# A change to a kernel

A Trainium2 kernel in raw Bass. Each change is traced through the code before it is run; then its result is given, and at the end why.

## The inputs

From the reference program:

~~~python
kernel_name = 'mk_gnn_preln_d2_gnn_r64_388e84'
~~~

The reference program's inputs, by name, type and shape:

~~~text
x: float32 [50000, 256]
src: int32 [12500]
dst: int32 [12500]
edge_attr_64: float32 [12500, 64]
edge_weight: float32 [12500]
L0_gnn_ln_g: float32 [256]
L0_gnn_ln_b: float32 [256]
L0_gnn_Wq: float32 [256, 256]
L0_gnn_bq: float32 [256]
L0_gnn_Wk: float32 [256, 256]
L0_gnn_bk: float32 [256]
L0_gnn_Wv: float32 [256, 256]
L0_gnn_bv: float32 [256]
L0_gnn_Wo: float32 [256, 256]
L0_gnn_bo: float32 [256]
L0_gnn_Wdk: float32 [256, 64]
L0_gnn_bdk: float32 [256]
L0_gnn_Wdv: float32 [256, 64]
L0_gnn_bdv: float32 [256]
L1_gnn_W: float32 [256, 256]
L1_gnn_b: float32 [256]
L1_gnn_W1: float32 [256, 256]
L1_gnn_b1: float32 [256]
L1_gnn_W2: float32 [256, 256]
L1_gnn_b2: float32 [256]
~~~

## The kernel

This version passes the check below. Parts that the changes do not touch are left out, as marked.

~~~python
from contextlib import ExitStack
import concourse.bass as bass
import numpy as np
from concourse import mybir
P = 128
D = 256
R = 64
N = 50000
E = 12500
KC = D // P
EC = -(-E // P)
ET = E - (EC - 1) * P
G = 4
GN = G * P
NG = -(-N // GN)
GT = (N - (NG - 1) * GN) // G
COLS = NG * G
ROWS = NG * GN
assert ROWS - N >= P
MESSAGE_STEPS = 7
PAIR_STEPS = 5
NODE_STEPS = 11
EP = EC // 2
AHEAD = 5
HOT_FIRST, HOT_LOOPS = 48, 80
HOT_STEP = 6
LOADS_AT = 72
CUTOFF = 5.0
EPS = 1e-5
PI = 3.14159265358979
# ... lines 31 to 34 left out
ALU = mybir.AluOpType
ACT = mybir.ActivationFunctionType
class Step:
    def __init__(self, off, reg=None, unroll=1):
        self.off, self.reg, self.unroll = off, reg, unroll
    def back(self, n):
        return Step(self.off - n, self.reg, self.unroll)
    def within(self, count):
        return self.reg is not None or 0 <= self.off < count
    def past(self, n):
        return self.reg is not None or self.off >= n
    def value(self, add=0, times=1):
        if self.reg is None:
            return (self.off + add) * times
        return self.reg * (self.unroll * times) + (self.off + add) * times
    def slot(self, ring):
        return self.off % ring
    def pair(self):
        return self.off // 2 % 2
    def turns(self, ring, times=16, add=1):
        if self.reg is None:
            return times * (self.off // ring + add)
        return self.reg * (times * (self.unroll // ring)) + times * (self.off // ring + add)
def run_steps(eng, count, depth, unroll, warm, body, start=0, head=None):
    first = -(-(depth + warm) // unroll)
    last = (count - 1) // unroll
    for s in range(start, first * unroll):
        body(Step(s))
    if head is not None:
        eng.addr_align(256, offset=head, max_nops=0)
    with eng.Fori(first, last) as reg:
        for u in range(unroll):
            body(Step(u, reg, unroll))
    for s in range(last * unroll, count + depth):
        body(Step(s))
def build(nc, x, ends, dst, src, edge_attr, edge_weight, columns, qkv_t, qkv_b, wo_in, wd_in, w_in, w1_in, w2_in,
          bo, b2, out):
    ctx = ExitStack()
    with ctx:
        def sb(name, shape, dt=F32):
            return ctx.enter_context(nc.sbuf_tensor(name, shape, dt))
        def ring(name, n, shape, dt=F32):
            return [sb(f"{name}{i}", shape, dt) for i in range(n)]
        def sem(name):
            return ctx.enter_context(nc.semaphore(name))
        def sems(name, n):
            return [sem(f"{name}_{i}") for i in range(n)]
        sums0 = nc.dram_tensor("sums0_dram", (ROWS + P, D), F32).ap()
        sums1 = nc.dram_tensor("sums1_dram", (ROWS + P, D), F32).ap()
        keys = nc.dram_tensor("keys_dram", (EC * P,), F32).ap()
        bank = ctx.enter_context(nc.psum_tensor("bank", [P, 8, 512], F32))
        identity = sb("identity", [P, P])
        before = sb("before", [P, 2 * P])
# ... lines 88 to 90 left out
        half_pi = sb("half_pi", [P, 1])
# ... lines 92 to 94 left out
        def place(taken, shape, dt=F32):
# ... lines 96 to 101 left out
            assert taken[0] <= EC * D
            view = room[0:shape[0], at0:at0 + words]
            if dt != F32:
                view = view.bitcast(dt)
# ... lines 106 to 110 left out
        def temp(shape, dt=F32):
            return place(early, shape, dt)
        wq_t = temp([P, KC, 3 * D])
        qkv_w = sb("qkv_w", [P, KC, 3 * D])
        wo_t = sb("wo_t", [P, KC, D])
        w_t = temp([P, KC, D])
# ... lines 117 to 122 left out
        b01_col = sb("b01_col", [P, KC])
        rows = temp([1, 3 * D])
        first_row = temp([P, P])
        e_dst = temp([EC, P], I32)
        src_f = sb("src_f", [P, EC])
        dst_f = sb("dst_f", [P, EC])
        ew_f = sb("ew_f", [P, EC])
        node_i = sb("node_i", [P, EC, 2], I32)
        e_key = temp([EC, P], I32)
        e_keyf = temp([EC, P])
        key_i = temp([P, EC, 2], I32)
        key_j = temp([P, EC, 2], I32)
        pkey = temp([P, EC])
        ckey = sb("ckey", [P, EC, 2])
        part_f = sb("part_f", [P, 1])
        valid = sb("valid", [P, EC])
        edge_no = temp([P, EC], I32)
        away = temp([P, EC])
        turns_i = temp([P, EC], I32)
        cut = sb("cut", [P, EC])
        off_d = sb("off_d", [P, EC])
        off_s = sb("off_s", [P, EC])
        norm = sb("norm", [P, EC])
        dump_f = sb("dump_f", [P, 2])
        dump_i = sb("dump_i", [P, 2], I32)
        iota_c = sb("iota_c", [P, COLS], F16)
        iota_p = temp([P, P], F16)
        iota_i = temp([P, COLS], I32)
        deg1 = temp([P, COLS])
        root = temp([P, COLS])
        turn = temp([P, COLS])
        some = temp([P, COLS])
        dinv = sb("dinv", [P, COLS])
        dinv2 = sb("dinv2", [P, COLS])
        hot_p = [temp([P, P]) for _ in range(4)]
        hot_c = [temp([P, COLS]) for _ in range(4)]
        s_ldw, s_rows, s_ends, s_ew, s_qkv = sem("s_ldw"), sem("s_rows"), sem("s_ends"), sem("s_ew"), sem("s_qkv")
        s_const, s_dve, s_pre_pe = sem("s_const"), sem("s_dve"), sem("s_pre_pe")
        s_fill, s_fill1, s_key, s_keys = sem("s_fill"), sem("s_fill1"), sem("s_key"), sem("s_keys")
        s_hot, s_hotmm, s_pass = sem("s_hot"), sem("s_hotmm"), sem("s_pass")
        s_fillrow, s_tab_sb, s_cos, s_zero = sem("s_fillrow"), sem("s_tab_sb"), sem("s_cos"), sem("s_zero")
        s_deg, s_rsq = sem("s_deg"), sem("s_rsq")
        s_turned, s_ready = sem("s_turned"), sem("s_ready")
        CG = ring("cg_", 3, [P, G, 2 * D])
        fill_b, fill_0 = CG[0][:, 0:2, :], CG[0][:, 2:4, :]
        rows_b = fill_b.rearrange("p a d -> p (a d)")
        rows_0 = fill_0.rearrange("p a d -> p (a d)")
        XS = [CG[1][:, i // 2, i % 2 * D:(i % 2 + 1) * D] for i in range(4)]
        G2 = [CG[2][:, i, :].rearrange("p (a d) -> p a d", a=2) for i in range(4)]
        Z2 = ring("z2_", 2, [P, 2, D])
# ... lines 173 to 177 left out
        VE = ring("ve_", 2, [P, 4, 2, 1])
        RS = ring("rs_", 2, [P, 3, 2, 1])
        nbz = ring("nbz_", 2, [P, 2, 2])
        zT = ring("zT_", 2, [P, 2 * KC, P])
        DS = ring("ds_", 2, [P, 2 * D])
        KD = ring("kd_", 2, [P, D])
# ... lines 184 to 188 left out
        EQ = [ring(f"eq{i}_", 2, [P, (i + 1) * P]) for i in range(2)]
        MSG = ring("msg_", 2, [P, D])
        ST = ring("stt_", 2, [P, 2, KC, P])
        UB4 = sb("ub4", [P, 4, D])
        UB = [UB4[:, i, :] for i in range(4)]
# ... lines 194 to 198 left out
        (m_st1, m_mv1, m_nm1, m_ve1, m_h, m_st2, m_mv2, m_ve, m_rs, m_nb, m_z, m_keep, m_T, m_zT, m_D, m_kv, m_q,
         m_ds, m_kd, m_at, m_sa, m_aa, m_eq, m_cnt, m_fst, m_idx, m_msg, m_S, m_ST, m_U, m_UB) = [
            sem("m_" + n) for n in ("st1 mv1 nm1 ve1 h st2 mv2 ve rs nb z keep T zT D kv q ds kd at sa aa eq cnt fst "
                                    "idx msg S ST U UB").split()]
        m_sc = sem("m_sc")
        def halved(t, i):
            return t[:, 2 * i:2 * i + 2, :].rearrange("p a d -> p (a d)").rearrange("p (a d) -> p a d", a=4)
# ... lines 206 to 214 left out
        EN = ring("en_", 2, [P, 2, 2 * P])
        sidx2 = ring("sidx2_", 4, [P, 2], I32)
        row_k = ring("row_k_", 2, [P, 2 * P])
        HT = ring("ht_", 2, [P, 2 * P])
# ... lines 219 to 222 left out
        fst2 = ring("fst2_", 4, [P, 2])
        n_row, n_key, n_c0, n_sc = sems("n_row", 2), sems("n_key", 2), sems("n_c0", 2), sem("n_sc")
        (n_x1, n_st, n_mv, n_ve, n_rs, n_nb, n_h, n_eq, n_cnt, n_en, n_fst, n_idx, n_U, n_UB, n_ht, n_look,
         n_sel, n_norm) = [sem("n_" + n) for n in "x1 st mv ve rs nb h eq cnt en fst idx U UB ht look sel norm".split()]
        def part(width):
            return place(late, [P, width])
        X = [part(G * D) for _ in range(4)]
        X1 = [part(G * D) for _ in range(8)]
        H = [part(G * D) for _ in range(2)]
        H1 = [part(G * D) for _ in range(2)]
        AG = [part(G * D) for _ in range(2)]
# ... lines 234 to 236 left out
        OUT = rooms[0:2]
# ... lines 238 to 242 left out
        (g_st, g_mv, g_ve, g_rs, g_rsd, g_nb, g_h, g_xh, g_h1, g_ag, g_T, g_hT, g_m1, g_rT, g_m2, g_fin) = [
            sem("g_" + n) for n in "st mv ve rs rsd nb h xh h1 ag T hT m1 rT m2 fin".split()]
        s_end2 = sem("s_end2")
        b2_rows = sb("b2_rows", [P, G * D])
        s_b2, g_bits, g_seed = sem("s_b2"), sem("g_bits"), sem("g_seed")
        def pass_on(eng, *waits):
            for s, v in waits:
                eng.wait_ge(s, v)
            if not all(isinstance(v, int) for _, v in waits):
                eng.sem_inc(s_pass)
        def group(t, k, parts=P):
            return t[bass.ds(k.value(0, GN), parts * G), :].rearrange("(p j) d -> p (j d)", j=G)
        def parts_of(k):
            return GT if k.reg is None and k.off == NG - 1 else P
        def last_pairs(messages2, nodes):
            for i in range(AHEAD):
                nodes(Step(i))
                if EP + 1 + i < EP + PAIR_STEPS:
                    messages2(Step(EP + 1 + i))
        block = ctx.enter_context(nc.Block())
        @block.sync
        def _(sp):
            sp.dma_start(rows_b, bo.rearrange("(a d) -> a d", a=1).broadcast_to([P, G * D])).then_inc(s_fillrow, 16)
            sp.dma_start(node_i[:, :, :], ends).then_inc(s_ends, 16)
            sp.dma_start(ew_f[:, :], edge_weight).then_inc(s_ew, 16)
            sp.dma_start(e_dst[:, :], dst.rearrange("(c p) -> c p", p=P)).then_inc(s_rows, 16)
            LATER = 4
            def load_edges(s):
                k = s
                q = k.slot(2)
                if k.within(EP):
                    if k.past(2):
                        pass_on(sp, (m_D, k.value(-1, 2)))
                    sp.dma_start(aT[q][0:R, :], edge_attr[:, bass.ds(k.value(0, 2 * P), 2 * P)]
                                 ).then_inc(m_attr[q], 16)
                    if k.past(2):
                        pass_on(sp, (m_eq, k.value(-1)))
                    sp.dma_start(row_d[q][:, :],
                                 dst[bass.ds(k.value(0, 2 * P), 2 * P)].rearrange("(a e) -> a e", a=1)
                                 .broadcast_to([P, 2 * P])).then_inc(m_row[q], 16)
                k = s.back(LATER)
                if k.within(EP):
                    for i in range(2):
                        sp.dma_start(sums1[bass.ds(k.value(0, 2 * GN) + i * GN, GN), :]
                                     .rearrange("(p j) d -> p (j d)", j=G), rows_0).then_inc(s_fill1, 16)
            assert NG == EC == 2 * EP
            for k in range(2):
                load_edges(Step(k))
            sp.wait_ge(s_fillrow, 16)
            for i in range(NG):
                if i in (LOADS_AT, LOADS_AT + 12):
                    load_edges(Step(2 + (i - LOADS_AT) // 12))
                sp.dma_start(group(sums0, Step(i)), rows_b).then_inc(s_fill, 16)
            sp.dma_start(sums0[ROWS:ROWS + P, :], rows_b[:, 0:D]).then_inc(s_fill, 16)
            sp.wait_ge(s_key, 1)
            sp.dma_start(keys.rearrange("(c p) -> c p", p=P), e_keyf[:, :]).then_inc(s_keys, 16)
            sp.wait_ge(s_zero, 1)
            sp.dma_start(sums1[ROWS:ROWS + P, :], rows_0[:, 0:D]).then_inc(s_fill1, 16)
            run_steps(sp, EP, LATER, 2, 2, load_edges, start=LATER)
            def load_src(s):
                k = s
                if k.within(EP):
# ... lines 305 to 308 left out
                    sp.dma_start(row_k[k.slot(2)][:, :],
                                 keys[bass.ds(k.value(0, 2 * P), 2 * P)].rearrange("(a e) -> a e", a=1)
                                 .broadcast_to([P, 2 * P])).then_inc(n_key[k.slot(2)], 16)
                    if k.past(2):
                        pass_on(sp, (n_eq, k.value(-1)))
                    sp.dma_start(row_s[k.slot(2)][:, :],
                                 src[bass.ds(k.value(0, 2 * P), 2 * P)].rearrange("(a e) -> a e", a=1)
                                 .broadcast_to([P, 2 * P])).then_inc(n_row[k.slot(2)], 16)
            run_steps(sp, EP, 0, 4, 4, load_src)
            sp.wait_ge(s_end2, 1)
            STORE = NODE_STEPS + 1
# ... lines 320 to 343 left out
        def _(pool):
            c = [0]
            def link(ins):
                c[0] += 1
                ins.then_inc(s_const, 1)
                pool.wait_ge(s_const, c[0])
            link(pool.iota(iota_i[:, :], [[1, COLS]], base=0, channel_multiplier=0))
            link(pool.memset(ones[:, :], 1.0))
            link(pool.affine_select(out=identity[:, :], in_=ones[:, :], compare_op=ALU.is_equal, fill=0.0,
                                    base=0, pattern=[[-1, P]], channel_multiplier=1))
            link(pool.memset(minus_half[:, :], -0.5))
            link(pool.iota(edge_no[:, :], [[P, EC]], base=0, channel_multiplier=1))
            link(pool.iota(dump_i[:, :], [[ROWS - N, 2]], base=N, channel_multiplier=1))
            link(pool.memset(before[:, 0:P], 1.0))
            link(pool.affine_select(out=lower, in_=ones[:, :], compare_op=ALU.is_gt, fill=0.0,
                                    base=0, pattern=[[-1, P]], channel_multiplier=1))
            last_node = pool.to_reg(N - 1)
            last_row = pool.to_reg(ROWS + P - 1)
            def inv_sqrt(var, to, ready, done, k):
                width = var.shape[1]
                pool.wait_ge(ready, k.value(1))
                pool.tensor_tensor(to, var, minus_half[:, 0:width].rearrange("p (a b) -> p a b", b=1),
                                   ALU.pow).then_inc(done, 1)
            def scatter_add(sums, idx, rows, done):
                pool.indirect_dma_start(sums, bass.IndirectOffsetOnAxis(idx, 0), rows, None,
                                        bounds_check=last_row, compute_op=ALU.add).then_inc(done, 16)
            def gather(to, table, idx, bound, done):
                pool.indirect_dma_start(to, None, table, bass.IndirectOffsetOnAxis(idx, 0), bounds_check=bound,
                                        oob_is_err=True).then_inc(done, 16)
            def gather_x(p):
                if p >= 2:
                    pool.wait_ge(m_h, p - 1)
                for k in (2 * p, 2 * p + 1):
                    gather(XS[k % 4], x, node_i[:, k, 1:2], last_node, m_x[p % 2])
                    gather(kept[:, k, :], x, node_i[:, k, 0:1], last_node, m_x[p % 2])
            def messages(p):
                if p < EP:
                    gather_x(p)
                k = p - 7
                if 0 <= k < EP:
                    pool.wait_ge(m_UB, k + 1)
                    pool.wait_ge(m_idx, k + 1)
                    if k >= 1:
                        pool.wait_ge(m_sc, 32 * k)
                    else:
                        pool.wait_ge(s_fill, 16 * (NG + 1))
                    for i in range(2):
                        scatter_add(sums0, sidx[:, 2 * k + i:2 * k + i + 1], UB[2 * (k % 2) + i], m_sc)
                k = p - 2
                if 0 <= k < EP:
                    if k >= 2:
                        pool.wait_ge(m_keep, k - 1)
                        pool.wait_ge(m_z, 2 * k - 2)
                    pool.wait_ge(m_ve, k + 1)
                    pool.tensor_tensor(RS[k % 2][:, :, :, :].rearrange("p a b c -> p (a b) c"),
                                       VE[k % 2][:, 1:4, :, :].rearrange("p a b c -> p (a b) c"),
                                       minus_half[:, 0:6].rearrange("p (a b) -> p a b", b=1), ALU.pow).then_inc(m_rs, 1)
            pool.wait_ge(s_ends, 16)
            for p in range(EP + MESSAGE_STEPS):
                messages(p)
            pool.wait_ge(m_sc, 16 * EC)
            def messages2(s):
                p = s.off
                if p < EP:
                    if p >= 2:
                        pool.wait_ge(n_x1, p - 1)
                    for i in range(2):
                        gather(C0[p % 2][:, i, :], sums0, node_i[:, 2 * p + i, 0:1], last_row, n_c0[p % 2])
                k = p - 1
                if 0 <= k < EP:
                    inv_sqrt(ve[k % 2][:, :, :], rs[k % 2][:, :, :], n_ve, n_rs, s.back(1))
                k = p - 5
                if 0 <= k < EP:
                    pool.wait_ge(n_UB, k + 1)
                    pool.wait_ge(n_idx, k + 1)
                    if k >= 1:
                        pool.wait_ge(n_sc, 32 * k)
                    else:
                        pool.wait_ge(s_fill1, 16 * (NG + 1))
                    for i in range(2):
                        scatter_add(sums1, sidx2[k % 4][:, i:i + 1], UB[2 * (k % 2) + i], n_sc)
            for p in range(EP + 1):
                messages2(Step(p))
            def nodes(s):
                k = s.back(2)
# ... lines 429 to 437 left out
                if k.within(NG + 4):
                    if k.reg is None and k.off > NG + 1:
                        pool.wait_ge(g_h1, k.value(-5))
                    inv_sqrt(b_ve[k.slot(2)][:, :, :], b_rs[k.slot(2)][:, :, :], g_ve, g_rs, k)
# ... lines 442 to 444 left out
        def _(dve):
            c = [0]
            def link(ins):
                c[0] += 1
                ins.then_inc(s_dve, 1)
                dve.wait_ge(s_dve, c[0])
            link(dve.memset(half_pi[:, :], PI / 2))
            dve.wait_ge(s_const, 1)
            link(dve.tensor_copy(iota_c[:, :], iota_i[:, :]))
            link(dve.tensor_copy(iota_p[:, :], iota_i[:, 0:P]))
            dve.wait_ge(s_ends, 16)
            link(dve.tensor_scalar(key_j[:, :, 1], node_i[:, :, 1], 2, P - 1, ALU.logical_shift_right,
                                   ALU.bitwise_and))
            link(dve.tensor_copy(pkey[:, :], key_j[:, :, 1]))
            link(dve.tensor_scalar(key_i[:, :, :], node_i[:, :, :], 9, 2, ALU.logical_shift_right,
                                   ALU.logical_shift_left))
            link(dve.tensor_scalar(key_j[:, :, :], node_i[:, :, :], G - 1, None, ALU.bitwise_and))
            link(dve.tensor_tensor(ckey[:, :, :], key_i[:, :, :], key_j[:, :, :], ALU.add))
            dve.wait_ge(s_ew, 16)
            def col(t, k, *i):
                return t[(slice(None), bass.ds(k.value(0), 1), *i)]
            def hot(k):
                q = k.slot(4)
                if k.past(4):
                    dve.wait_ge(s_hotmm, k.value(-3))
                dve.tensor_scalar(hot_p[q][:, :], iota_p[:, :], col(pkey, k), col(ew_f, k), ALU.is_equal, ALU.mult)
                dve.tensor_scalar(hot_c[q][:, :], iota_c[:, :], col(ckey, k, 1), None, ALU.is_equal).then_inc(s_hot, 1)
            def cosine():
                link(dve.tensor_scalar(away[:, :], ew_f[:, :], -1.0, None, ALU.mult))
                link(dve.tensor_tensor(away[:, :], away[:, :], ew_f[:, :], ALU.max))
                link(dve.tensor_scalar(cut[:, :], away[:, :], PI / CUTOFF, None, ALU.mult))
                link(dve.tensor_scalar(turns_i[:, :], cut[:, :], 0.5 / PI, None, ALU.mult))
                link(dve.tensor_copy(away[:, :], turns_i[:, :]))
                link(dve.scalar_tensor_tensor(cut[:, :], away[:, :], -2 * PI, cut[:, :], ALU.mult, ALU.add))
                link(dve.tensor_scalar(away[:, :], cut[:, :], -1.0, None, ALU.mult))
                link(dve.tensor_tensor(cut[:, :], cut[:, :], away[:, :], ALU.max))
                link(dve.tensor_scalar(away[:, :], cut[:, :], -1.0, 2 * PI, ALU.mult, ALU.add))
                link(dve.tensor_tensor(cut[:, :], cut[:, :], away[:, :], ALU.min))
                dve.tensor_scalar(cut[:, :], cut[:, :], 0.0, PI, ALU.max, ALU.min).then_inc(s_cos, 1)
            def edges():
                dve.wait_ge(s_const, 8)
                link(dve.tensor_copy(dump_f[:, :], dump_i[:, :]))
                link(dve.tensor_scalar(part_f[:, :], dump_f[:, 0:1], float(-N), None, ALU.add))
                link(dve.tensor_copy(dst_f[:, :], node_i[:, :, 0]))
                link(dve.tensor_copy(src_f[:, :], node_i[:, :, 1]))
                link(dve.tensor_scalar(valid[:, :], edge_no[:, :], float(E), None, ALU.is_lt))
                for t, ends_f in ((off_d, dst_f), (off_s, src_f)):
                    for i in range(2):
                        link(dve.tensor_scalar(t[:, :].rearrange("p (c a) -> p c a", a=2)[:, :, i],
                                               ends_f[:, :].rearrange("p (c a) -> p c a", a=2)[:, :, i],
                                               dump_f[:, i:i + 1], None, ALU.subtract))
                    link(dve.tensor_tensor(t[:, :], t[:, :], valid[:, :], ALU.mult))
                dve.wait_ge(s_rows, 16)
                link(dve.tensor_scalar(e_key[:, :], e_dst[:, :], 2, P - 1, ALU.logical_shift_right, ALU.bitwise_and))
                dve.tensor_copy(e_keyf[:, :], e_key[:, :]).then_inc(s_key, 1)
                dve.wait_ge(s_cos, 2)
                link(dve.tensor_scalar(cut[:, :], cut[:, :], 0.5, 0.5, ALU.mult, ALU.add))
                link(dve.tensor_scalar(away[:, :], ew_f[:, :], CUTOFF, None, ALU.is_lt))
                link(dve.tensor_tensor(cut[:, :], cut[:, :], away[:, :], ALU.mult))
                link(dve.tensor_tensor(cut[:, :], cut[:, :], valid[:, :], ALU.mult))
            def weights():
                dve.wait_ge(s_pre_pe, 1)
                for i, w in enumerate((0, 512)):
                    wide = min(512, 3 * D - w)
                    for c in range(KC):
                        link(dve.tensor_tensor(qkv_w[:, c, w:w + wide], qkv_w[:, c, w:w + wide], bank[:, i, 0:wide],
                                               ALU.subtract))
                link(dve.tensor_tensor(qkv_w[0:1, 0, 0:2 * D], rows[:, 0:2 * D], bank[0:1, 4, :], ALU.add))
                link(dve.tensor_tensor(qkv_w[0:1, 0, 2 * D:3 * D], rows[:, 2 * D:3 * D], bank[0:1, 5, 0:D], ALU.add))
                dve.wait_ge(s_pre_pe, 2)
                link(dve.tensor_copy(w01[:, :, :].rearrange("p k d -> p (k d)"), bank[:, 3, :]))
                dve.tensor_tensor(b01_col[:, :], b1_col, bank[:, 2, 0:KC], ALU.add).then_inc(s_ready, 1)
            def degrees():
                dve.wait_ge(s_hotmm, EC)
                link(dve.tensor_scalar(deg1[:, :], bank[:, 6, 0:COLS], 1.0, None, ALU.add))
                link(dve.tensor_scalar(some[:, :], deg1[:, :], 0.0, None, ALU.is_gt))
                dve.tensor_scalar(deg1[:, :], deg1[:, :], 1e-30, None, ALU.max).then_inc(s_deg, 1)
            def inverse_roots():
                dve.wait_ge(s_rsq, 1)
                link(dve.reciprocal(root[:, :], root[:, :]))
                link(dve.tensor_tensor(turn[:, :], root[:, :], root[:, :], ALU.mult))
                link(dve.tensor_tensor(turn[:, :], turn[:, :], deg1[:, :], ALU.mult))
                link(dve.tensor_scalar(turn[:, :], turn[:, :], -0.5, 1.5, ALU.mult, ALU.add))
                link(dve.tensor_tensor(root[:, :], root[:, :], turn[:, :], ALU.mult))
                link(dve.tensor_tensor(dinv[:, :], root[:, :], some[:, :], ALU.mult))
                dve.tensor_tensor(dinv2[:, :], dinv[:, :], dinv[:, :], ALU.mult).then_inc(s_tab_sb, 1)
            for k in range(4):
                hot(Step(k))
            link(dve.memset(first_row[:, :], 0.0))
            link(dve.memset(first_row[0:1, :], 1.0))
            cosine()
            with dve.Fori(1, HOT_FIRST // 4) as reg:
                for u in range(4):
                    hot(Step(u, reg, 4))
            for i in range(2):
                link(dve.memset(aT[i][R:R + 1, :], 1.0))
                link(dve.memset(Z2[i][:, :, 0:1], 1.0))
            edges()
            weights()
            dve.memset(fill_0, 0.0).then_inc(s_zero, 1)
            with dve.Fori(HOT_FIRST // 4, HOT_LOOPS // 4) as reg:
                for u in range(4):
                    hot(Step(u, reg, 4))
            def pair_of(t, k, *i):
                return t[(slice(None), bass.ds(k.value(0, 2), 2), *i)]
            def messages(s):
                a, g, z, m = s.back(1), s.back(2), s.back(3), s.back(4)
                if a.within(EP):
                    q = a.slot(2)
                    dve.wait_ge(m_x[q], a.turns(2, 64))
                    for i in range(2):
                        dve.bn_stats(st1[q][:, 0, i, :], XS[2 * q + i])
                    for i in range(2):
# ... lines 558 to 560 left out
                def key(i):
                    q = m.slot(2)
                    dve.wait_ge(m_kv, m.value(0, 2) + i + 1)
                    dve.wait_ge(m_ds, m.value(0, 2) + i + 1)
                    dve.tensor_tensor(KD[i][:, :], bank[:, 2 + i, 0:D], DS[i][:, 0:D], ALU.mult).then_inc(m_kd, 1)
                def attend(i):
                    dve.wait_ge(m_q, m.value(0, 2) + i + 1)
                    dve.wait_ge(m_kd, m.value(0, 2) + i + 1)
                    dve.tensor_tensor_reduce(junk[i][:, :], bank[:, 4 + 3 * i, 0:D], KD[i][:, :], 1.0, 0.0,
                                             ALU.mult, ALU.add, at[m.slot(2)][:, i:i + 1]).then_inc(m_at, 1)
# ... lines 571 to 603 left out
                if m.within(EP):
# ... lines 605 to 608 left out
                    for i in range(2):
                        ins = dve.tensor_scalar(EQ[i][q][:, :], row_d[q][:, 0:(i + 1) * P],
                                                dst_f[:, bass.ds(m.value(0, 2) + i, 1)], None, ALU.is_equal)
                    ins.then_inc(m_eq, 1)
                if g.within(EP):
# ... lines 614 to 634 left out
                if m.within(EP):
                    attend(1)
                    q = m.slot(2)
                    dve.wait_ge(m_cnt, m.value(1))
                    dve.scalar_tensor_tensor(fst[q][:, :], cnt[q][:, :], 0.5, pair_of(off_d, m), ALU.is_lt,
                                             ALU.mult).then_inc(m_fst, 1)
                if g.within(EP):
# ... lines 642 to 646 left out
                if m.within(EP):
                    q = m.slot(2)
                    dve.wait_ge(m_fst, m.value(1))
                    dve.tensor_tensor(pair_of(sidx, m), fst[q][:, :], dump_f[:, :], ALU.add).then_inc(m_idx, 1)
                    dve.wait_ge(m_sa, m.value(1))
                    dve.tensor_tensor(aa[q][:, :], sa[q][:, :], pair_of(cut, m), ALU.mult).then_inc(m_aa, 1)
                    dve.wait_ge(m_aa, m.value(1))
                    if m.past(1):
                        dve.wait_ge(m_S, m.value(0))
                    for i in range(2):
                        dve.scalar_tensor_tensor(MSG[i][:, :], bank[:, 2 + i, D:2 * D], aa[q][:, i:i + 1],
                                                 DS[i][:, D:2 * D], ALU.mult, ALU.mult).then_inc(m_msg, 1)
                if s.reg is None and 1 <= s.off <= 3:
                    at0 = HOT_LOOPS + HOT_STEP * (s.off - 1)
                    for k in range(at0, min(at0 + HOT_STEP, EC)):
                        hot(Step(k))
                if s.reg is None and s.off == 3:
                    degrees()
                if s.reg is None and s.off == 5:
                    inverse_roots()
            run_steps(dve, EP, MESSAGE_STEPS, 2, 2, messages)
            dve.wait_ge(m_keep, EP)
            def cols(t, k, *i):
                return t[(slice(None), bass.ds(k.value(0, 2), 2), *i)]
            dve.wait_ge(s_fill, 16 * (NG + 1))
            dve.wait_ge(s_fill1, 16 * (NG + 1))
            def messages2(s):
                v = s.back(2)
                z = v.slot(2)
                if v.within(EP):
                    dve.wait_ge(n_rs, v.value(1))
# ... lines 678 to 681 left out
                if k.within(EP):
                    dve.wait_ge(n_key[q], k.turns(2))
                    if k.past(2):
                        dve.wait_ge(n_look, k.value(-1))
                    dve.tensor_scalar(HT[q][:, :], row_k[q][:, :], part_f[:, 0:1], None, ALU.is_equal).then_inc(n_ht, 1)
                a = s.back(1)
                q = a.slot(2)
                if a.within(EP):
# ... lines 690 to 701 left out
                    for i in range(2):
                        ins = dve.tensor_scalar(EQ2[q][:, i, :], row_s[q][:, :],
                                                src_f[:, bass.ds(a.value(0, 2) + i, 1)], None, ALU.is_equal)
                    ins.then_inc(n_eq, 1)
                    dve.wait_ge(n_x1, a.value(1))
# ... lines 707 to 744 left out
            def nodes(s):
# ... lines 746 to 781 left out
                if k.within(NG):
# ... lines 783 to 786 left out
                    for j in range(G):
                        at0 = slice(j * D, (j + 1) * D)
                        ins = dve.scalar_tensor_tensor(AG[k.slot(2)][:, at0], S1[k.slot(4)][:, at0],
                                                       dinv[:, bass.ds(k.value(0, G) + j, 1)],
                                                       H1[k.slot(2)][:, at0], ALU.mult, ALU.add)
                    ins.then_inc(g_ag, 1)
            last_pairs(messages2, nodes)
            run_steps(dve, NG, NODE_STEPS, 8, 4, nodes, start=AHEAD, head=0)
        @block.scalar
        def _(act):
            act.dma_start(vectors[:, :, :], columns).then_inc(s_qkv, 16)
            act.dma_start(wq_t[:, :, :], qkv_t.rearrange("(c p) k -> p c k", p=P)).then_inc(s_qkv, 16)
            act.dma_start(rows[:, :], qkv_b.rearrange("(a d) -> a d", a=1)).then_inc(s_ldw, 16)
            act.dma_start(wd_t[:, :], wd_in).then_inc(s_ldw, 16)
            for t, w in ((w_t, w_in), (w1_raw, w1_in), (wo_t, wo_in), (w2_sb, w2_in)):
                act.dma_start(t[:, :, :], w.rearrange("(c p) k -> p c k", p=P)).then_inc(s_ldw, 16)
            act.dma_start(b2_rows[:, :], b2.rearrange("(a d) -> a d", a=1).broadcast_to([P, G * D])).then_inc(s_b2, 16)
            act.wait_ge(s_cos, 1)
            act.wait_ge(s_dve, 1)
            act.activation(cut[:, :], cut[:, :], ACT.Sin, bias=half_pi[:, 0:1], scale=-1.0).then_inc(s_cos, 1)
            act.wait_ge(s_qkv, 32)
            for k in range(KC):
                ins = act.activation(qkv_w[:, k, :], wq_t[:, k, :], ACT.Copy, scale=g_col[:, k:k + 1])
            ins.then_inc(s_turned, 1)
            def messages(s):
                if s.reg is None and s.off == 4:
                    act.wait_ge(s_deg, 1)
                    act.activation(root[:, :], deg1[:, :], ACT.Sqrt).then_inc(s_rsq, 1)
                def turned(i):
                    k = s.back(4)
                    act.wait_ge(m_T, k.value(0, 2) + i + 1)
                    if k.past(1):
                        act.wait_ge(m_q, k.value(-1, 2) + i + 1)
                    act.activation(zT[i][:, :, :].rearrange("p a e -> p (a e)"), bank[:, 0, :],
                                   ACT.Copy).then_inc(m_zT, 1)
                if s.back(4).within(EP):
                    turned(0)
                k = s.back(7)
# ... lines 825 to 830 left out
                def silu_d(i):
                    k = s.back(4)
                    act.wait_ge(m_D, k.value(0, 2) + i + 1)
                    if k.past(1):
                        act.wait_ge(m_msg, k.value(-1, 2) + i + 1)
                    act.activation(DS[i][:, :], bank[:, 1, :], ACT.Silu).then_inc(m_ds, 1)
                if s.back(4).within(EP):
                    silu_d(0)
                def scaled(i):
                    k = s.back(3)
                    q = k.slot(2)
                    act.wait_ge(m_nb, k.value(1))
                    if k.past(1):
                        act.wait_ge(m_T, k.value(-1, 2) + i + 1)
                    for e in range(2):
                        ins = act.activation(Z2[i][:, e, 1:D], G2[2 * q + i][:, e, 1:D], ACT.Identity,
                                             bias=nbz[q][:, e, i:i + 1], scale=RS[q][:, 1 + e, i, :])
                    ins.then_inc(m_z, 1)
                if s.back(4).within(EP):
# ... lines 850 to 856 left out
                if k.within(EP):
# ... lines 858 to 862 left out
                    for i in range(2):
                        act.activation(G2[2 * q + i][:, 0, :], XS[2 * q + i], ACT.Relu, bias=nm1[q][:, 0, i:i + 1])
                        ins = act.activation(G2[2 * q + i][:, 1, :], kept[:, bass.ds(k.value(0, 2) + i, 1), :]
                                             .rearrange("p a d -> p (a d)"), ACT.Relu, bias=nm1[q][:, 1, i:i + 1])
                    ins.then_inc(m_h, 1)
                k = s.back(5)
# ... lines 869 to 881 left out
            def messages2(s):
                k = s.back(4)
                q = k.slot(2)
                if k.within(EP):
                    act.wait_ge(n_U, k.value(1))
                    if k.past(2):
                        act.wait_ge(n_sc, k.value(-1, 32))
                    act.activation(UB4[:, 2 * q:2 * q + 2, :].rearrange("p a d -> p (a d)"), bank[:, q, :],
                                   ACT.Copy).then_inc(n_UB, 1)
                k = s.back(2)
                q = k.slot(2)
                if k.within(EP):
                    act.wait_ge(n_nb, k.value(1))
                    if k.past(2):
                        act.wait_ge(n_U, k.value(-1))
                    for i in range(2):
                        ins = act.activation(H1e[q][:, i, :], X1e[q][:, i, :], ACT.Relu, bias=nb[q][:, i, :],
                                             scale=rs[q][:, i, :])
                    ins.then_inc(n_h, 1)
            run_steps(act, EP, 1, 4, PAIR_STEPS + 3, messages2)
            def nodes(s):
# ... lines 903 to 910 left out
                if k.within(NG):
# ... lines 912 to 914 left out
                    for j in range(G):
                        ins = act.activation(H1[k.slot(2)][:, j * D:(j + 1) * D], X1[k.slot(8)][:, j * D:(j + 1) * D],
                                             ACT.Relu, bias=b_nb[k.back(-4).slot(2)][:, G + j, :],
                                             scale=b_rs[k.back(-4).slot(2)][:, G + j, :])
                    ins.then_inc(g_h1, 1)
                k = s.back(1)
                if k.within(NG):
# ... lines 922 to 924 left out
                    for j in range(G):
                        ins = act.activation(H[k.slot(2)][:, j * D:(j + 1) * D], X[k.slot(4)][:, j * D:(j + 1) * D],
                                             ACT.Relu, bias=b_nb[k.slot(2)][:, j, :], scale=b_rs[k.slot(2)][:, j, :])
                    ins.then_inc(g_h, 1)
                k = s.back(8)
                if k.within(NG):
# ... lines 931 to 933 left out
                    for c in range(KC):
                        ins = act.activation(rT[k.slot(2)][:, c * GN:(c + 1) * GN], bank[:, 2 + c, :], ACT.Relu,
                                             bias=b01_col[:, c:c + 1])
                    ins.then_inc(g_rT, 1)
                if k.within(NG):
# ... lines 939 to 949 left out
        def _(pe):
            def hot(k):
                q = k.slot(4)
                pe.wait_ge(s_hot, k.value(1))
                first, last = k.reg is None and k.off == 0, k.reg is None and k.off == EC - 1
                pe.matmul(bank[:, 6, 0:COLS], hot_p[q][:, :], hot_c[q][:, :], start=first, stop=last).then_inc(s_hotmm, 1)
            for k in range(4):
                hot(Step(k))
            with pe.Fori(1, HOT_FIRST // 4) as reg:
                for u in range(4):
                    hot(Step(u, reg, 4))
            pe.wait_ge(s_ldw, 96)
            pe.wait_ge(s_turned, 1)
            for i in range(3):
                for k in range(KC):
                    ins = pe.matmul(bank[0:3, 4 + i // 2, (i % 2) * D:(i % 2 + 1) * D],
                                    b_col[:, k:k + 1].broadcast_to([P, 3]), wq_t[:, k, i * D:(i + 1) * D],
                                    start=(k == 0), stop=(k == KC - 1))
            for i, w in enumerate((0, 512)):
                wide = min(512, 3 * D - w)
                ins = pe.matmul(bank[:, i, 0:wide], first_row[:, :], qkv_w[:, 0, w:w + wide], start=True, stop=True)
            ins.then_inc(s_pre_pe, 1)
            for m in range(KC):
                for k in range(KC):
                    pe.matmul(bank[:, 3, m * D:(m + 1) * D], w_t[:, k, m * P:(m + 1) * P], w1_raw[:, k, :],
# ... lines 975 to 979 left out
            ins.then_inc(s_pre_pe, 1)
            with pe.Fori(HOT_FIRST // 4, HOT_LOOPS // 4) as reg:
                for u in range(4):
                    hot(Step(u, reg, 4))
            for k in range(HOT_LOOPS, EC):
                hot(Step(k))
            pe.wait_ge(s_const, 8)
            def messages(s):
                m = s.back(4)
# ... lines 989 to 991 left out
                def turn(k, i):
                    pe.wait_ge(m_z, k.value(0, 2) + i + 1)
                    if i or k.past(1):
                        pe.wait_ge(m_zT, k.value(0, 2) + i)
                    for e in range(2):
                        for c in range(KC):
                            ins = pe.transpose(bank[:, 0, (e * KC + c) * P:(e * KC + c + 1) * P],
                                               Z2[i][:, e, c * P:(c + 1) * P], identity[:, :])
                    ins.then_inc(m_T, 1)
                def project(i):
                    k = m
                    if i == 0 and not k.past(1):
                        pe.wait_ge(s_ready, 1)
                    if i == 0:
# ... lines 1006 to 1013 left out
                    for c in range(KC):
                        ins = pe.matmul(bank[:, 2 + i, :], zT[i][:, c, :], qkv_w[:, c, D:3 * D], start=(c == 0),
                                        stop=(c == KC - 1))
                    ins.then_inc(m_kv, 1)
# ... lines 1018 to 1055 left out
            def messages2(s):
                k = s
                q = k.slot(2)
                if k.within(EP):
                    if not k.past(1):
                        for done, n in ((m_msg, EC), (m_at, EC), (m_ST, EP)):
                            pe.wait_ge(done, n)
                    pe.wait_ge(n_ht, k.value(1))
                    if k.past(2):
                        pe.wait_ge(n_sel, k.value(-1))
                    for i in range(2):
                        ins = pe.matmul(bank[:, 2 + 2 * q + i, 0:COLS], HT[q][:, i * P:(i + 1) * P], dinv[:, :],
                                        start=True, stop=True)
                    ins.then_inc(n_look, 1)
                k = s.back(3)
                q = k.slot(2)
                if k.within(EP):
                    pe.wait_ge(n_en, k.value(1))
                    pe.wait_ge(n_h, k.value(1))
                    if k.past(2):
                        pe.wait_ge(n_UB, k.value(-1))
                    for to in range(2):
                        for i in range(2):
                            ins = pe.matmul(bank[:, q, to * D:(to + 1) * D], EN[q][:, i, to * P:(to + 1) * P],
                                            H1e[q][:, i, :], start=(i == 0), stop=(i == 1))
                    ins.then_inc(n_U, 1)
            run_steps(pe, EP, 1, 4, PAIR_STEPS + 3, messages2)
            def open_banks():
                for done, n in ((m_at, EC), (m_ST, EP), (m_UB, EP), (m_zT, EC), (n_sel, EP)):
                    pe.wait_ge(done, n)
                for to in range(4, 8):
                    ins = pe.matmul(bank[:, to, :], identity[:, :], w01[:, :, :].rearrange("p k d -> p (k d)"),
                                    start=True, stop=True)
                ins.then_inc(g_bits, 1)
# ... lines 1090 to 1125 left out
def laid_out(inputs):
    def i(name):
        return np.asarray(inputs[name])
    edges = EC * P
# ... lines 1130 to 1137 left out
    return {
# ... lines 1139 to 1153 left out
        'bo': np.tile(i('L0_gnn_bo'), G),
        'b2': np.tile(i('L1_gnn_b2'), G),
    }
def kernel(**inputs):
# ... lines 1158 to 1161 left out
    for name, a in laid_out(inputs).items():
        a = np.ascontiguousarray(a)
        arrays[f"in_{name}_dram"] = a
        args.append(nc.dram_tensor(f"in_{name}_dram", a.shape, mybir.dt.from_np(a.dtype), kind="ExternalInput").ap())
    args.append(nc.dram_tensor("out_0_dram", (N, D), F32, kind="ExternalOutput").ap())
# ... lines 1167 to 1170 left out
~~~

## The check

Each version is built for the chip and then run in the instruction-level simulator with its race detector on. The run must end, and the outputs must be finite and agree with the reference within bounds. A version can fail by a data race, a semaphore race, a deadlock, NaN or inf, wrong values, a read of memory that it has not written, or a refusal by the build. The simulator fills memory that was never written with NaN and refuses most reads of bytes that still belong to an earlier tile.

## Change 1, to the kernel above

~~~diff
--- before.py
+++ after.py
@@ -157,6 +157,7 @@
         hot_p = [temp([P, P]) for _ in range(4)]
         hot_c = [temp([P, COLS]) for _ in range(4)]
         s_ldw, s_rows, s_ends, s_ew, s_qkv = sem("s_ldw"), sem("s_rows"), sem("s_ends"), sem("s_ew"), sem("s_qkv")
+        s_edges = sem("s_edges")
         s_const, s_dve, s_pre_pe = sem("s_const"), sem("s_dve"), sem("s_pre_pe")
         s_fill, s_fill1, s_key, s_keys = sem("s_fill"), sem("s_fill1"), sem("s_key"), sem("s_keys")
         s_hot, s_hotmm, s_pass = sem("s_hot"), sem("s_hotmm"), sem("s_pass")
@@ -262,9 +263,9 @@
         block = ctx.enter_context(nc.Block())
         @block.sync
         def _(sp):
-            sp.dma_start(rows_b, bo.rearrange("(a d) -> a d", a=1).broadcast_to([P, G * D])).then_inc(s_fillrow, 16)
             sp.dma_start(node_i[:, :, :], ends).then_inc(s_ends, 16)
             sp.dma_start(ew_f[:, :], edge_weight).then_inc(s_ew, 16)
+            sp.dma_start(rows_b, bo.rearrange("(a d) -> a d", a=1).broadcast_to([P, G * D])).then_inc(s_fillrow, 16)
             sp.dma_start(e_dst[:, :], dst.rearrange("(c p) -> c p", p=P)).then_inc(s_rows, 16)
             LATER = 4
             def load_edges(s):
@@ -355,6 +356,8 @@
             link(pool.iota(edge_no[:, :], [[P, EC]], base=0, channel_multiplier=1))
             link(pool.iota(dump_i[:, :], [[ROWS - N, 2]], base=N, channel_multiplier=1))
             link(pool.memset(before[:, 0:P], 1.0))
+            link(pool.memset(first_row[:, :], 0.0))
+            link(pool.memset(first_row[0:1, :], 1.0))
             link(pool.affine_select(out=lower, in_=ones[:, :], compare_op=ALU.is_gt, fill=0.0,
                                     base=0, pattern=[[-1, P]], channel_multiplier=1))
             last_node = pool.to_reg(N - 1)
@@ -398,8 +401,23 @@
                     pool.tensor_tensor(RS[k % 2][:, :, :, :].rearrange("p a b c -> p (a b) c"),
                                        VE[k % 2][:, 1:4, :, :].rearrange("p a b c -> p (a b) c"),
                                        minus_half[:, 0:6].rearrange("p (a b) -> p a b", b=1), ALU.pow).then_inc(m_rs, 1)
+            def edges():
+                link(pool.tensor_copy(dump_f[:, :], dump_i[:, :]))
+                link(pool.tensor_scalar(part_f[:, :], dump_f[:, 0:1], float(-N), None, ALU.add))
+                link(pool.tensor_copy(dst_f[:, :], node_i[:, :, 0]))
+                link(pool.tensor_copy(src_f[:, :], node_i[:, :, 1]))
+                link(pool.tensor_scalar(valid[:, :], edge_no[:, :], float(E), None, ALU.is_lt))
+                for t, ends_f in ((off_d, dst_f), (off_s, src_f)):
+                    for i in range(2):
+                        link(pool.tensor_scalar(t[:, :].rearrange("p (c a) -> p c a", a=2)[:, :, i],
+                                               ends_f[:, :].rearrange("p (c a) -> p c a", a=2)[:, :, i],
+                                               dump_f[:, i:i + 1], None, ALU.subtract))
+                    link(pool.tensor_tensor(t[:, :], t[:, :], valid[:, :], ALU.mult))
+                pool.sem_inc(s_edges)
             pool.wait_ge(s_ends, 16)
             for p in range(EP + MESSAGE_STEPS):
+                if p == 2:
+                    edges()
                 messages(p)
             pool.wait_ge(m_sc, 16 * EC)
             def messages2(s):
@@ -481,36 +499,24 @@
                 link(dve.tensor_scalar(away[:, :], cut[:, :], -1.0, 2 * PI, ALU.mult, ALU.add))
                 link(dve.tensor_tensor(cut[:, :], cut[:, :], away[:, :], ALU.min))
                 dve.tensor_scalar(cut[:, :], cut[:, :], 0.0, PI, ALU.max, ALU.min).then_inc(s_cos, 1)
-            def edges():
-                dve.wait_ge(s_const, 8)
-                link(dve.tensor_copy(dump_f[:, :], dump_i[:, :]))
-                link(dve.tensor_scalar(part_f[:, :], dump_f[:, 0:1], float(-N), None, ALU.add))
-                link(dve.tensor_copy(dst_f[:, :], node_i[:, :, 0]))
-                link(dve.tensor_copy(src_f[:, :], node_i[:, :, 1]))
-                link(dve.tensor_scalar(valid[:, :], edge_no[:, :], float(E), None, ALU.is_lt))
-                for t, ends_f in ((off_d, dst_f), (off_s, src_f)):
-                    for i in range(2):
-                        link(dve.tensor_scalar(t[:, :].rearrange("p (c a) -> p c a", a=2)[:, :, i],
-                                               ends_f[:, :].rearrange("p (c a) -> p c a", a=2)[:, :, i],
-                                               dump_f[:, i:i + 1], None, ALU.subtract))
-                    link(dve.tensor_tensor(t[:, :], t[:, :], valid[:, :], ALU.mult))
-                dve.wait_ge(s_rows, 16)
-                link(dve.tensor_scalar(e_key[:, :], e_dst[:, :], 2, P - 1, ALU.logical_shift_right, ALU.bitwise_and))
-                dve.tensor_copy(e_keyf[:, :], e_key[:, :]).then_inc(s_key, 1)
+            def cut_off():
                 dve.wait_ge(s_cos, 2)
                 link(dve.tensor_scalar(cut[:, :], cut[:, :], 0.5, 0.5, ALU.mult, ALU.add))
                 link(dve.tensor_scalar(away[:, :], ew_f[:, :], CUTOFF, None, ALU.is_lt))
                 link(dve.tensor_tensor(cut[:, :], cut[:, :], away[:, :], ALU.mult))
                 link(dve.tensor_tensor(cut[:, :], cut[:, :], valid[:, :], ALU.mult))
-            def weights():
+            def subtract_first(i, c):
+                w = (0, 512)[i]
+                wide = min(512, 3 * D - w)
                 dve.wait_ge(s_pre_pe, 1)
-                for i, w in enumerate((0, 512)):
-                    wide = min(512, 3 * D - w)
-                    for c in range(KC):
-                        link(dve.tensor_tensor(qkv_w[:, c, w:w + wide], qkv_w[:, c, w:w + wide], bank[:, i, 0:wide],
-                                               ALU.subtract))
-                link(dve.tensor_tensor(qkv_w[0:1, 0, 0:2 * D], rows[:, 0:2 * D], bank[0:1, 4, :], ALU.add))
-                link(dve.tensor_tensor(qkv_w[0:1, 0, 2 * D:3 * D], rows[:, 2 * D:3 * D], bank[0:1, 5, 0:D], ALU.add))
+                link(dve.tensor_tensor(qkv_w[:, c, w:w + wide], qkv_w[:, c, w:w + wide], bank[:, i, 0:wide],
+                                       ALU.subtract))
+            def bias_row(i):
+                w = (0, 512)[i]
+                wide = min(512, 3 * D - w)
+                link(dve.tensor_tensor(qkv_w[0:1, 0, w:w + wide], rows[:, w:w + wide], bank[0:1, 4 + i, 0:wide],
+                                       ALU.add))
+            def folded():
                 dve.wait_ge(s_pre_pe, 2)
                 link(dve.tensor_copy(w01[:, :, :].rearrange("p k d -> p (k d)"), bank[:, 3, :]))
                 dve.tensor_tensor(b01_col[:, :], b1_col, bank[:, 2, 0:KC], ALU.add).then_inc(s_ready, 1)
@@ -530,19 +536,10 @@
                 dve.tensor_tensor(dinv2[:, :], dinv[:, :], dinv[:, :], ALU.mult).then_inc(s_tab_sb, 1)
             for k in range(4):
                 hot(Step(k))
-            link(dve.memset(first_row[:, :], 0.0))
-            link(dve.memset(first_row[0:1, :], 1.0))
-            cosine()
-            with dve.Fori(1, HOT_FIRST // 4) as reg:
-                for u in range(4):
-                    hot(Step(u, reg, 4))
             for i in range(2):
                 link(dve.memset(aT[i][R:R + 1, :], 1.0))
                 link(dve.memset(Z2[i][:, :, 0:1], 1.0))
-            edges()
-            weights()
-            dve.memset(fill_0, 0.0).then_inc(s_zero, 1)
-            with dve.Fori(HOT_FIRST // 4, HOT_LOOPS // 4) as reg:
+            with dve.Fori(1, HOT_LOOPS // 4) as reg:
                 for u in range(4):
                     hot(Step(u, reg, 4))
             def pair_of(t, k, *i):
@@ -660,8 +657,24 @@
                     at0 = HOT_LOOPS + HOT_STEP * (s.off - 1)
                     for k in range(at0, min(at0 + HOT_STEP, EC)):
                         hot(Step(k))
+                        j = k - at0
+                        if s.off == 1 and j < 4:
+                            subtract_first(j // 2, j % 2)
+                        if s.off == 2 and j < 2:
+                            bias_row(j)
+                        if s.off == 2 and j == 3:
+                            folded()
+                if s.reg is None and s.off == 2:
+                    cosine()
                 if s.reg is None and s.off == 3:
+                    dve.memset(fill_0, 0.0).then_inc(s_zero, 1)
                     degrees()
+                    dve.wait_ge(s_edges, 1)
+                    cut_off()
+                    dve.wait_ge(s_rows, 16)
+                    link(dve.tensor_scalar(e_key[:, :], e_dst[:, :], 2, P - 1, ALU.logical_shift_right,
+                                           ALU.bitwise_and))
+                    dve.tensor_copy(e_keyf[:, :], e_key[:, :]).then_inc(s_key, 1)
                 if s.reg is None and s.off == 5:
                     inverse_roots()
             run_steps(dve, EP, MESSAGE_STEPS, 2, 2, messages)
@@ -801,14 +814,15 @@
             for t, w in ((w_t, w_in), (w1_raw, w1_in), (wo_t, wo_in), (w2_sb, w2_in)):
                 act.dma_start(t[:, :, :], w.rearrange("(c p) k -> p c k", p=P)).then_inc(s_ldw, 16)
             act.dma_start(b2_rows[:, :], b2.rearrange("(a d) -> a d", a=1).broadcast_to([P, G * D])).then_inc(s_b2, 16)
-            act.wait_ge(s_cos, 1)
-            act.wait_ge(s_dve, 1)
-            act.activation(cut[:, :], cut[:, :], ACT.Sin, bias=half_pi[:, 0:1], scale=-1.0).then_inc(s_cos, 1)
             act.wait_ge(s_qkv, 32)
             for k in range(KC):
                 ins = act.activation(qkv_w[:, k, :], wq_t[:, k, :], ACT.Copy, scale=g_col[:, k:k + 1])
             ins.then_inc(s_turned, 1)
             def messages(s):
+                if s.reg is None and s.off == 3:
+                    act.wait_ge(s_cos, 1)
+                    act.wait_ge(s_dve, 1)
+                    act.activation(cut[:, :], cut[:, :], ACT.Sin, bias=half_pi[:, 0:1], scale=-1.0).then_inc(s_cos, 1)
                 if s.reg is None and s.off == 4:
                     act.wait_ge(s_deg, 1)
                     act.activation(root[:, :], deg1[:, :], ACT.Sqrt).then_inc(s_rsq, 1)
@@ -959,6 +973,7 @@
                 for u in range(4):
                     hot(Step(u, reg, 4))
             pe.wait_ge(s_ldw, 96)
+            pe.wait_ge(s_const, 10)
             pe.wait_ge(s_turned, 1)
             for i in range(3):
                 for k in range(KC):
~~~

### Trace

1. The hunks, in order.
 - New semaphore `s_edges`.
 - SP: the `rows_b` load goes behind the `node_i` and `ew_f` loads.
 - Pool: two `first_row` memsets are linked on `s_const` before `lower`. A new Pool `edges()` writes `dump_f`, `part_f`, `dst_f`, `src_f`, `valid`, `off_d`, `off_s`, runs at p == 2, then does `sem_inc(s_edges)`.
 - DVE: `edges` and `weights` are split into `cut_off`, `subtract_first`, `bias_row` and `folded`. The hot loops merge into `Fori(1, 20)`. The aT and Z2 memsets come first.
 - DVE `messages`: weight pieces at steps 1 and 2, `cosine` at the end of step 2; `fill_0`, `degrees`, `cut_off` and the key ops at the end of step 3.
 - ACT: the Sin moves to the start of step 3.
 - PE: `wait_ge(s_const, 10)` is added.

2. SP order. `s_fillrow` is still waited before the first read of `rows_b`. The other loads have their own semaphores, so the swap closes.

3. `s_const` counts. `iota_i` 1, `ones` 2, `identity` 3, `minus_half` 4, `edge_no` 5, `dump_i` 6, `before` 7, `first_row` 8 and 9, `lower` 10. PE reads `first_row` only after waiting for 10. PE's later `wait_ge(s_const, 8)` no longer covers `lower` by itself, but the same queue has already waited for 10. DVE's `wait_ge(s_const, 1)` still covers `iota_i`. `edges` adds 5 + 2·3 = 11 links, reaching 21. All increments come from one chained Pool stream, so no wait can be met by a different increment.

4. Does DVE lose anything with its removed `wait_ge(s_const, 8)`? Among what it guarded are `dump_i` and `edge_no`, now read on Pool behind Pool's own links. Printed DVE reads of the results are: `valid` in `cut_off` after `dve.wait_ge(s_edges, 1)`; `dst_f`, `off_d` and `dump_f` under `m.within(EP)`, m = s − 4, so step 4 on; `part_f` and `src_f` in `messages2`. The wait sits at the end of step 3, ahead of all of them.

5. Is `pool.sem_inc(s_edges)` a completion signal? The Trainium skill's PSUM page warns that an increment on a sequencer instruction can fire before engine work completes. Here the last engine instruction goes through `link`, whose `pool.wait_ge(s_const, c[0])` holds the sequencer until 21 is reached. Every earlier link was also waited for, so the increment follows completed writes.

6. Are the Pool operands legal? All are SBUF, with [P,1] pointer scalars and copies of int32 into fp32. `node_i` is loaded: `pool.wait_ge(s_ends, 16)` precedes the loop. The scalar `dump_f` was written several links earlier with waits, so neither the same-engine hazard nor the cross-core one applies. `first_row[0:1]` overwrites after a linked wait.

7. Shared room. `edge_no`, `rows`, `away` and `e_keyf` are temps in a room sized `EC * D`, and gathers write `kept`. Part of `place` is left out, so the addresses cannot be fixed. By step 3 `gather_x(p)` has waited `m_h >= p - 1`, so only the first few pairs are in flight. `deg1` and `root` already live to step 5 in the base, longer than any of the temps DVE now uses late. `e_keyf` is still read by an SP DMA issued after the 99 fills, as its program position shows. No overlap can be shown.

8. Hot loop. `Fori(1, 20)` covers k = 4 to 79, prologue steps 80–85, 86–91 and 92–97: 98 in all. PE stops at 48 for `s_ldw` 96 (six loads), `s_const` 10 and `s_turned`. ACT raises `s_turned` after `s_qkv` alone, the Sin no longer standing before it. DVE blocks on `s_hotmm` meanwhile, but none of PE's three waits depends on DVE. That closes.

9. Weights. Step 1, j 0..3: (i,c) = (0,0), (0,1), (1,0), (1,1), each waiting `s_pre_pe` 1. Step 2: `bias_row(0)` has w 0, wide 512, bank 4; `bias_row(1)` has w 512, wide 256, bank 5. That matches the PE writes `4 + i // 2`. The row overwrite comes after the subtraction of row 0, as before. `folded` at j = 3 raises `s_ready`.

10. Could PE overwrite banks before DVE reads them? `turn` writes bank 0 after `m_z`, which needs ACT's `scaled` behind `m_nb`. `m_nb` belongs to a stage of DVE whose lines are left out; the z stage is s − 3, so step 3 at the earliest, after step 1's linked subtractions. For banks 1 to 5, `project(0)` waits `s_ready`, raised behind the linked reads of 0, 1, 4, 5 and 3, with the bank 2 read carrying the increment. Bank 6 is read by `degrees` at step 3, unchanged. While DVE subtracts from 0 and 1, PE writes 3, 2 and 6, so there is no bank clash on the printed lines.

11. Cosine handshake. DVE end of step 2 gives `s_cos` 1; ACT start of step 3 does the Sin and gives 2; DVE end of step 3 waits for 2. Could ACT's steps 0 to 2 need DVE step 4? Its printed stages there produce h for early pairs, whose inputs from DVE come from stage a, at most step 2 and ahead of the tail block. Some waits are left out; nothing printed closes a cycle. `half_pi` is covered by `s_dve` 1. First use of `cut` in the loop is `pair_of(cut, m)` at step 4, after linked `cut_off`.

12. SP cycle? SP's `load_edges(2)` at fill 72 waits `m_D` 2 and `m_eq` 1, reached by PE and DVE at step 4. DVE step 3 needs `s_rows`, issued at the start; `s_edges`, from Pool before `messages(2)`; and `s_cos`. None needs later SP work. `s_key` and `s_zero` are both raised at step 3, before SP waits on them. Pool's `s_fill` wait comes at p = 7. No loop forms.

13. aT and Z2 memsets. They are linked before all `messages`, touch row R and column 0 only, and reach PE through the `s_ready` and `m_z` chains. Prologue steps run 0 to 9 (`first` = 5, unroll 2), so every special block has `s.reg is None` and is emitted once.

14. Weighing: no fault found. The riskiest new access is DVE's read of Pool-written `valid`/`dst_f`/`off_d`, closed by `dve.wait_ge(s_edges, 1)` behind Pool's linked waits. Next is the late subtraction from bank 0, closed by the `m_nb` to `m_z` order. The forecast is a pass, with some doubt left by the omitted lines.

Verdict before the run: it passes the check (chance of passing: 86 in 100).

### Result

The version passed the check.

## Why change 1 passed

A near version deadlocked:

~~~text
DeadlockException: Deadlock detected!
simulate(): machine quiescent with 48 timeline(s) still parked — deadlock:
  core 0 I-134: parked on SemWait { wait: SyncWait { sync_type: semaphore, id: 144, ant_name: Some("m_D"), wait_mode: sem_ge_imm, wait_value: Some(2), wait_reg: None }, receive_overhead_ns: 0 }
  core 0 I-2435: parked on SemWait { wait: SyncWait { sync_type: semaphore, id: 134, ant_name: Some("m_h"), wait_mode: sem_ge_imm, wait_value: Some(1), wait_reg: None }, receive_overhead_ns: 7 }
  core 0 I-5477: parked on SemWait { wait: SyncWait { sync_type: semaphore, id: 118, ant_name: Some("s_cos"), wait_mode: sem_ge_imm, wait_value: Some(1), wait_reg: None }, receive_overhead_ns: 4 }
[cut]
~~~

From that version to this one:

~~~diff
--- before.py
+++ after.py
@@ -500,4 +500,5 @@
                 link(dve.tensor_tensor(cut[:, :], cut[:, :], away[:, :], ALU.min))
                 dve.tensor_scalar(cut[:, :], cut[:, :], 0.0, PI, ALU.max, ALU.min).then_inc(s_cos, 1)
+            def cut_off():
                 dve.wait_ge(s_cos, 2)
                 link(dve.tensor_scalar(cut[:, :], cut[:, :], 0.5, 0.5, ALU.mult, ALU.add))
@@ -664,9 +665,11 @@
                         if s.off == 2 and j == 3:
                             folded()
+                if s.reg is None and s.off == 2:
+                    cosine()
                 if s.reg is None and s.off == 3:
                     dve.memset(fill_0, 0.0).then_inc(s_zero, 1)
                     degrees()
                     dve.wait_ge(s_edges, 1)
-                    cosine()
+                    cut_off()
                     dve.wait_ge(s_rows, 16)
                     link(dve.tensor_scalar(e_key[:, :], e_dst[:, :], 2, P - 1, ALU.logical_shift_right,
@@ -816,8 +819,9 @@
                 ins = act.activation(qkv_w[:, k, :], wq_t[:, k, :], ACT.Copy, scale=g_col[:, k:k + 1])
             ins.then_inc(s_turned, 1)
-            act.wait_ge(s_cos, 1)
-            act.wait_ge(s_dve, 1)
-            act.activation(cut[:, :], cut[:, :], ACT.Sin, bias=half_pi[:, 0:1], scale=-1.0).then_inc(s_cos, 1)
             def messages(s):
+                if s.reg is None and s.off == 3:
+                    act.wait_ge(s_cos, 1)
+                    act.wait_ge(s_dve, 1)
+                    act.activation(cut[:, :], cut[:, :], ACT.Sin, bias=half_pi[:, 0:1], scale=-1.0).then_inc(s_cos, 1)
                 if s.reg is None and s.off == 4:
                     act.wait_ge(s_deg, 1)
~~~

The easiest break was the `s_cos` handshake between DVE and ACT. ACT raises `m_h` inside `messages`.

In the near version ACT stood at `act.wait_ge(s_cos, 1)` before `messages`, while DVE ran `cosine()` only at the end of step 3. Pool's `gather_x(2)` waits for `m_h` 1, and DVE step 3 waits for `m_x[0]` at 128, which needs pair 2's gathers. DVE therefore could not reach `cosine()`. The message shows waits on `s_cos` 1 and `m_h` 1, likely ACT for the first and DVE or Pool for the second, since DVE's stage g at step 2 waits for `m_h` 1 too. The parked `m_D` 2 is likely SP's `load_edges` for step 2, a consequence. The printed ids do not name the engines.

Here the Sin and its wait sit under `if s.reg is None and s.off == 3` on ACT, so earlier ACT steps can raise `m_h`. `cosine()` runs at the end of DVE step 2, where stage `a` is pair 1, which Pool gathers without an `m_h` wait. `cut_off()` carries `dve.wait_ge(s_cos, 2)` and stays in step 3, one step after `s_cos` 1. The deciding rule comes from the code: each engine's stream waits in order, so a wait placed ahead of a loop blocks all that the loop signals. The message confirms the parked waits.

The trace in hindsight. The forecast was right. Step 11 decided it: it placed `s_cos` 1, the Sin and `s_cos` 2 in order and asked whether ACT's early steps need a later DVE step. It did not name the `m_h` to `m_x` link, which the printed lines give. Steps 7, 10 and 11 rested partly on left-out lines: the room layout, the `m_nb` stage and some ACT waits. The pass settles in the simulator that no race on the shared room or banks and no cycle arose; a chip was not run. The counts hold: `s_const` 10 and then 21, 98 hot steps, 99 fills for `sums0`, and prologue steps 0 to 9.

To carry over. When a one-time handshake is moved into a software-pipelined loop, check on both engines which step's signals stand behind each wait, and that the partner reaches its increment without them, gathers on a third engine included.
